# A change to a kernel

A Trainium2 kernel in Tile for eight cores. Each change is traced through the code before it is run; then its result is given, and at the end why.

## The inputs

From the reference program:

~~~python
kernel_name = 'mk_adaln_d2_jaxref_r4_6d753e'
~~~

The reference program's inputs, by name, type and shape, before any split over the cores:

~~~text
L0_attn_X: bfloat16 [2, 2048, 256]
L0_attn_W_q: bfloat16 [256, 256]
L0_attn_W_k: bfloat16 [256, 256]
L0_attn_W_v: bfloat16 [256, 256]
L0_attn_W_o: bfloat16 [256, 256]
L0_ffn_gate_w: bfloat16 [8, 256]
L0_ffn_expert_w: bfloat16 [8, 256, 256]
L0_c: bfloat16 [2, 256]
L0_wmod: bfloat16 [256, 1536]
L1_attn_key: bfloat16 [512, 4, 256]
L1_attn_value: bfloat16 [512, 4, 256]
L1_attn_u_w: bfloat16 [512, 256]
L1_attn_u_b: bfloat16 [512]
L1_attn_v_w: bfloat16 [512, 256]
L1_attn_v_b: bfloat16 [512]
L1_attn_o_w: bfloat16 [256, 512]
L1_attn_o_b: bfloat16 [256]
L1_attn_pos: bfloat16 [8, 511]
L1_attn_zero: bfloat16 [8, 1]
L1_attn_neg: bfloat16 [8, 511]
L1_ffn_ln_w: bfloat16 [256]
L1_ffn_Wg: bfloat16 [256, 8]
L1_ffn_bg: bfloat16 [8]
L1_ffn_W1a: bfloat16 [8, 256, 1024]
L1_ffn_b1a: bfloat16 [8, 1024]
L1_ffn_W1b: bfloat16 [8, 256, 1024]
L1_ffn_b1b: bfloat16 [8, 1024]
L1_ffn_W2: bfloat16 [8, 1024, 256]
L1_ffn_b2: bfloat16 [8, 256]
L1_c: bfloat16 [2, 256]
L1_wmod: bfloat16 [256, 1536]
~~~

## The kernel

This version passes the check below.

~~~python
import contextlib
import numpy as np
import ml_dtypes
import concourse.bass as bass
import concourse.tile as tile
from concourse import mybir
from concourse.kernels.custom_comms.mesh import tile_mesh_allgather_device, tile_mesh_alltoall_device
F32 = mybir.dt.float32
BF = mybir.dt.bfloat16
AF = mybir.ActivationFunctionType
OP = mybir.AluOpType
AX = mybir.AxisListType
RG = [list(range(8))]
NPBF = ml_dtypes.bfloat16
def input_shard_spec():
    hg = ("core_b", "hbm")
    return {
        "L0_attn_W_q": (hg, None),
        "L0_attn_W_k": (hg, None),
        "L0_attn_W_v": (hg, None),
    }
def _consts():
    perm = np.zeros((64, 3 * 128 + 64), np.float32)
    for h in range(4):
        for d in range(16):
            src = 16 * h + d
            rot_src = 16 * h + (d ^ 1)
            sgn = -1.0 if d % 2 == 0 else 1.0
            perm[src, 32 * h + d] = 1.0
            perm[rot_src, 32 * h + 16 + d] = sgn
            for r in range(2):
                perm[src, 128 + 32 * h + 16 * r + d] = 1.0
                perm[rot_src, 256 + 32 * h + 16 * r + d] = sgn
    perm[:, 384:] = np.eye(64)
    theta = 10000.0 ** (-2.0 * np.arange(8, dtype=np.float32) / 16)
    ang = np.arange(2048, dtype=np.float32)[None, :] * theta[:, None].astype(np.float32)
    cos, sin = np.cos(ang), np.sin(ang)
    tq = np.zeros((128, 2048), np.float32)
    tck = np.zeros((128, 2048), np.float32)
    tsk = np.zeros((128, 2048), np.float32)
    for h in range(4):
        for d in range(16):
            tq[32 * h + d] = cos[d // 2]
            tq[32 * h + 16 + d] = sin[d // 2]
            for r in range(2):
                tck[32 * h + 16 * r + d] = cos[d // 2]
                tsk[32 * h + 16 * r + d] = sin[d // 2]
    rope = np.stack([tq, tck, tsk], 1)
    ident = np.eye(128, dtype=np.float32)
    tri = (np.arange(128)[None, :] >= np.arange(128)[:, None]).astype(np.float32)
    tri4 = np.concatenate([tri, tri], 1)
    ones = np.ones((128, 128), np.float32)
    zz = np.zeros((128, 128), np.float32)
    c128 = np.concatenate([ident, tri4, ones, zz, ident, zz], 1)
    sel = np.zeros((8, 8 * 128 + 512), np.float32)
    for e in range(8):
        sel[e, e * 128 : (e + 1) * 128] = 1.0
        sel[e, 1024 + e * 64 : 1024 + (e + 1) * 64] = 1.0
    neg = -1e30 * (np.arange(128)[None, :] > np.arange(128)[:, None]).astype(np.float32)
    hsel = np.repeat(np.eye(4, dtype=np.float32), 32, 0)
    gd = np.concatenate([neg, neg.T, hsel], 1)
    rev = np.tile(8.0 - np.arange(8, dtype=np.float32), (128, 4))
    return perm, rope, c128, sel, rev, gd
def kernel(tc, ins, outs):
    nc = tc.nc
    V, S, G, T = nc.vector, nc.scalar, nc.gpsimd, nc.tensor
    out = outs[0]
    perm_np, rope_np, c128_np, sel_np, rev_np, gd_np = _consts()
    perm_d = nc.inline_tensor(perm_np.astype(NPBF), name="perm_c")
    rope_d = nc.inline_tensor(rope_np.astype(NPBF), name="rope_c")
    c128_d = nc.inline_tensor(c128_np.astype(NPBF), name="c128_c")
    sel_d = nc.inline_tensor(sel_np.astype(NPBF), name="sel_c")
    gd_d = nc.inline_tensor(gd_np.astype(NPBF), name="gd_c")
    rev_d = nc.inline_tensor(rev_np[:, :16].copy(), name="rev_c")
    pid_d = nc.inline_tensor((np.arange(8) // 4).astype(np.float32).reshape(8, 1), name="pid_c")
    pid = nc.sync.partition_id()
    with contextlib.ExitStack() as es:
        cp = es.enter_context(tc.sbuf_pool(name="cp", bufs=1))
        ps = es.enter_context(tc.psum_pool(name="ps", bufs=4))
        po = es.enter_context(tc.psum_pool(name="po", bufs=3))
        wk = es.enter_context(tc.sbuf_pool(name="wkb", bufs=1))
        ea = contextlib.ExitStack()
        ap = ea.enter_context(tc.sbuf_pool(name="ap", bufs=1))
        wa_ = ea.enter_context(tc.sbuf_pool(name="wka", bufs=2))
        def big(shape, dt=F32):
            return ps.tile(shape, dt, tag="S", name="psS")
        def gen(shape, dt=F32):
            return po.tile(shape, dt, tag="g", name="psG")
        def ld(eng, shape, src, name, dt=BF, pool=None):
            t = (pool or cp).tile(shape, dt, name=name)
            eng.dma_start(t[:], src)
            return t
        def bc(ap2, shape):
            return ap2.rearrange("p (a o) -> p a o", o=1).broadcast_to(shape)
        X = ins["L0_attn_X"]
        xb = X[bass.ds(pid // 4, 1)].rearrange("b (t p) d -> p (b t) d", p=128)
        def slot(tag, n=6144):
            return cp.tile([128, n], BF, tag=tag, name=tag)
        bh = slot("slot_bh", 8192)
        batch_x = bh[:, 0:4096].rearrange("p (a b) -> p a b", a=16)
        hT = bh[:, 4096:8192].rearrange("p (a b) -> p a b", a=2)
        rope = slot("slot_rope")[:, :].rearrange("p (a b) -> p a b", a=3)
        wmall = slot("slot_wm")
        wts = slot("slot_wts")
        wmv = [ins[f"L{l}_wmod"].rearrange("(k p) f -> p k f", p=128) for l in range(2)]
        cT = [ap.tile([128, 2, 2], BF, name=f"cT{l}") for l in range(2)]
        wm = [wmall[:, 3072 * l : 3072 * l + 3072].rearrange("p (a b) -> p a b", a=2) for l in range(2)]
        nc.sync.dma_start(batch_x[:, 0:4, :], xb[:, 0:4, :])
        for l in range(2):
            for b in range(2):
                nc.scalar.dma_start(cT[l][:, :, b : b + 1], ins[f"L{l}_c"][b].rearrange("(k p o) -> p k o", p=128, o=1))
        nc.gpsimd.dma_start(wm[0][:, :, 0:512], wmv[0][:, :, 0:512])
        c128 = ld(nc.sync, [128, 896], c128_d[:, :], "c128")
        wq = ld(nc.gpsimd, [64, 256], ins["L0_attn_W_q"][:, :], "wq", pool=ap)
        wkk = ld(nc.gpsimd, [64, 256], ins["L0_attn_W_k"][:, :], "wkk", pool=ap)
        wv = ld(nc.gpsimd, [64, 256], ins["L0_attn_W_v"][:, :], "wv", pool=ap)
        perm = ld(nc.sync, [64, 448], perm_d[:, :], "perm", pool=ap)
        gd = ld(nc.gpsimd, [128, 260], gd_d[:, :], "gd", pool=ap)
        pidp = ap.tile([128, 1], F32, name="pidp")
        nc.sync.dma_start(pidp[:], pid_d[bass.ds(pid, 1), :].to_broadcast([128, 1]))
        nc.sync.dma_start(rope[:, :, 0:512], rope_d[:, :, 0:512])
        for q in range(1, 4):
            nc.sync.dma_start(batch_x[:, 4 * q : 4 * q + 4, :], xb[:, 4 * q : 4 * q + 4, :])
            nc.sync.dma_start(rope[:, :, q * 512 : (q + 1) * 512], rope_d[:, :, q * 512 : (q + 1) * 512])
        nc.sync.dma_start(wm[0][:, :, 512:1536], wmv[0][:, :, 512:1536])
        nc.sync.dma_start(wm[1], wmv[1])
        xo = cp.tile([128, 2, 2, 256], BF, name="xo")
        xr = X.rearrange("b (j r p) d -> r p j b d", j=2, r=8)
        for j in range(2):
            nc.sync.dma_start(xo[:, j], xr[bass.ds(pid, 1)][0, :, j])
        sel = ld(nc.sync, [8, 1536], sel_d[:, :], "sel")
        wo = ld(nc.sync, [128, 2, 256], ins["L0_attn_W_o"].rearrange("(k p) d -> p k d", p=128), "wo", pool=ap)
        gw = ld(nc.sync, [8, 256], ins["L0_ffn_gate_w"][:, :], "gw", pool=ap)
        ew = wts[:, 0:4096].rearrange("p (e k h) -> p e k h", e=8, k=2)
        nc.sync.dma_start(ew, ins["L0_ffn_expert_w"].rearrange("e (k p) h -> p e k h", p=128))
        rev = ld(nc.sync, [128, 2, 8], rev_d[:, :].rearrange("p (a b) -> p a b", a=2), "rev", F32)
        uw = wts[:, 4096:5120].rearrange("p (k h) -> p k h", k=4)
        nc.sync.dma_start(uw, ins["L1_attn_u_w"].rearrange("(k p) h -> p k h", p=128))
        vw = wts[:, 5120:6144].rearrange("p (k h) -> p k h", k=4)
        nc.sync.dma_start(vw, ins["L1_attn_v_w"].rearrange("(k p) h -> p k h", p=128))
        ow = ld(nc.sync, [128, 2, 512], ins["L1_attn_o_w"].rearrange("(k p) h -> p k h", p=128), "ow", pool=ap)
        rows = ap.tile([16, 128], BF, name="rows")
        nc.sync.dma_start(rows[0:4], ins["L1_attn_u_b"].rearrange("(m p) -> m p", p=128))
        nc.sync.dma_start(rows[4:8], ins["L1_attn_v_b"].rearrange("(m p) -> m p", p=128))
        nc.sync.dma_start(rows[8:10], ins["L1_ffn_ln_w"].rearrange("(m p) -> m p", p=128))
        zpn = ap.tile([8, 3], BF, name="zpn")
        nc.sync.dma_start(zpn[:, 0:1], ins["L1_attn_zero"][:, :])
        nc.sync.dma_start(zpn[:, 1:2], ins["L1_attn_pos"][:, 0:1])
        nc.sync.dma_start(zpn[:, 2:3], ins["L1_attn_neg"][:, 0:1])
        ob = ld(nc.sync, [1, 256], ins["L1_attn_o_b"].rearrange("(o f) -> o f", o=1), "ob")
        bg = ld(nc.sync, [1, 8], ins["L1_ffn_bg"].rearrange("(o f) -> o f", o=1), "bg")
        wg = ld(nc.sync, [128, 2, 8], ins["L1_ffn_Wg"].rearrange("(k p) e -> p k e", p=128), "wg")
        b1 = ap.tile([128, 128], BF, name="b1")
        nc.sync.dma_start(b1[0:64], ins["L1_ffn_b1a"].rearrange("e (m p) -> (e m) p", p=128))
        nc.sync.dma_start(b1[64:128], ins["L1_ffn_b1b"].rearrange("e (m p) -> (e m) p", p=128))
        b2 = ld(nc.sync, [8, 256], ins["L1_ffn_b2"][:, :], "b2")
        w1a, w1b, w2 = [], [], []
        def load_expert(e, t):
            w1a.append(t[:, 0:2048].rearrange("p (k f) -> p k f", k=2))
            w1b.append(t[:, 2048:4096].rearrange("p (k f) -> p k f", k=2))
            w2.append(t[:, 4096:6144].rearrange("p (k f) -> p k f", k=8))
            nc.sync.dma_start(w1a[e], ins["L1_ffn_W1a"][e].rearrange("(k p) f -> p k f", p=128))
            nc.sync.dma_start(w1b[e], ins["L1_ffn_W1b"][e].rearrange("(k p) f -> p k f", p=128))
            nc.sync.dma_start(w2[e], ins["L1_ffn_W2"][e].rearrange("(k p) f -> p k f", p=128))
        ident = c128[:, 0:128]
        tri2 = c128[:, 128:384].rearrange("p (a b) -> p a b", a=2)
        ones = c128[:, 384:512]
        def idpad(k):
            return c128[:, 640 - 128 * k : 896 - 128 * k]
        half = cp.tile([128, 4], F32, name="half")
        V.memset(half[:], 0.5)
        econ = cp.tile([128, 2], F32, name="econ")
        V.memset(econ[:], float(np.e))
        mhalf = cp.tile([128, 4], F32, name="mhalf")
        V.memset(mhalf[:], -0.5)
        order = es.enter_context(contextlib.ExitStack())
        order.enter_context(tc.manual_schedule(engines={mybir.EngineType.DVE}))
        def ln_apply(dst, src, n, wkp, nm):
            for _ in ln_steps(dst, src, n, wkp, nm):
                pass
        def ln_steps(dst, src, n, wkp, nm):
            st = wkp.tile([128, n, 6], F32, name=f"st{nm}")
            mv = wkp.tile([128, n, 2], F32, name=f"mv{nm}")
            rs = wkp.tile([128, n], F32, name=f"rs{nm}")
            for i in range(n):
                V.bn_stats(st[:, i, :], src[:, i, :])
                V.bn_aggr(mv[:, i, :], st[:, i, :])
            V.tensor_scalar(rs[:], mv[:, :, 1], 1e-5, None, OP.add)
            G.tensor_tensor(rs[:], rs[:], mhalf[:, 0:n], OP.pow)
            yield 0
            for i in range(n):
                V.tensor_scalar(dst[:, i, :], src[:, i, :], mv[:, i, 0:1], rs[:, i : i + 1], OP.subtract, OP.mult)
        xns, lns = {}, {}
        def ln_stats(q):
            xns[q] = wa_.tile([128, 4, 256], BF, name="xn", bufs=2)
            lns[q] = ln_steps(xns[q], batch_x[:, 4 * q : 4 * q + 4, :], 4, wa_, "a")
            next(lns[q])
        def ln_finish(q):
            for _ in lns[q]:
                pass
        ln_stats(0)
        sil = []
        for l in range(2):
            th = ap.tile([128, 2, 2], F32, name=f"th{l}")
            S.activation(th[:], cT[l][:], AF.Tanh, scale=0.5)
            sf = ap.tile([128, 2, 2], F32, name=f"sf{l}")
            cf = ap.tile([128, 2, 2], F32, name=f"cf{l}")
            V.tensor_scalar(cf[:], cT[l][:], 0.5, None, OP.mult)
            V.scalar_tensor_tensor(sf[:], th[:], 1.0, cf[:], OP.add, OP.mult)
            sh = ap.tile([128, 2, 2], BF, name=f"sh{l}")
            V.tensor_copy(sh[:], sf[:])
            sl = ap.tile([128, 2, 2], BF, name=f"sl{l}")
            V.tensor_sub(sl[:], sf[:], sh[:])
            sil.append((sh, sl))
        modT = [cp.tile([128, 12, 2], F32, name=f"modT{l}") for l in range(2)]
        def mods(l, c0, c1):
            pm = gen([128, 12, 2])
            for ch in range(c0, c1):
                n = 0
                for k in range(2):
                    for part in sil[l]:
                        T.matmul(pm[:, ch, :], lhsT=wm[l][:, k, ch * 128 : (ch + 1) * 128], rhs=part[:, k, :],
                                 start=(n == 0), stop=(n == 3))
                        n += 1
            V.tensor_copy(modT[l][:, c0:c1, :], pm[:, c0:c1, :])
            for ch in (2, 8):
                if c0 <= ch < c1:
                    V.tensor_scalar(modT[l][:, ch : ch + 2, :], modT[l][:, ch : ch + 2, :], 1.0, None, OP.add)
            for ch in (4, 10):
                if c0 <= ch < c1:
                    g = modT[l][:, ch : ch + 2, :]
                    sgn = ap.tile([128, 2, 2], F32, name=f"sgn{l}{ch}")
                    mag = ap.tile([128, 2, 2], F32, name=f"mag{l}{ch}")
                    V.tensor_scalar(sgn[:], g, 0.0, 2.0, OP.is_ge, OP.mult)
                    V.tensor_scalar(mag[:], g, -1.0, 0.25, OP.mult, OP.max)
                    V.tensor_tensor(mag[:], mag[:], g, OP.max)
                    V.scalar_tensor_tensor(g, sgn[:], 1.0, mag[:], OP.subtract, OP.mult)
        mods(0, 0, 4)
        dm = ap.tile([128, 4], F32, name="dm")
        ma = ap.tile([128, 4], F32, name="ma")
        V.tensor_sub(dm[:], modT[0][:, 0:4, 1], modT[0][:, 0:4, 0])
        V.scalar_tensor_tensor(ma[:], dm[:], pidp[:, 0:1], modT[0][:, 0:4, 0], OP.mult, OP.add)
        wqT = ap.tile([128, 2, 448], BF, name="wqT")
        for k in range(2):
            pw = gen([128, 448])
            T.matmul(pw[:, 0:128], lhsT=wq[:, k * 128 : (k + 1) * 128], rhs=perm[:, 0:128], start=True, stop=True)
            T.matmul(pw[:, 128:384], lhsT=wkk[:, k * 128 : (k + 1) * 128], rhs=perm[:, 128:384], start=True, stop=True)
            T.matmul(pw[:, 384:448], lhsT=wv[:, k * 128 : (k + 1) * 128], rhs=perm[:, 384:448], start=True, stop=True)
            S.copy(wqT[:, k, :], pw[:])
        ln_finish(0)
        ln_stats(1)
        qT = ap.tile([128, 2048], BF, name="qT")
        kTm = ap.tile([128, 4, 2048], BF, name="kTm")
        fb = ap.tile([128, 8, 64], BF, name="fb")
        nm = ap.tile([128, 2, 16, 4], F32, name="nm")
        for lo in (512, 1024, 1536):
            G.memset(kTm[:, :, lo : lo + 512], 0.0)
        va = ap.tile([128, 16, 4, 17], BF, name="va")
        G.memset(va[:, :, :, 16:17], 1.0)
        for lo, hi in ((0, 512),):
            for h in range(4):
                S.copy(kTm[:, h, lo:hi].rearrange("p (a b) -> p a b", b=128), c128[:, 512:640].rearrange("p (o f) -> p o f", o=1).broadcast_to([128, (hi - lo) // 128, 128]))
        snd = [cp.tile([128, 8, 64], BF, name=f"snd{j}") for j in range(2)]
        rcv = [cp.tile([128, 8, 64], BF, name=f"rcv{j}") for j in range(2)]
        pnorm = {}
        def stage_a(q):
            sl = slice(q * 512, (q + 1) * 512)
            xn = xns[q]
            pts = []
            for k in range(2):
                pt = gen([128, 512], BF)
                for i in range(4):
                    T.transpose(pt[:, i * 128 : (i + 1) * 128], xn[:, i, k * 128 : (k + 1) * 128], ident)
                pts.append(pt)
            for k in range(2):
                if q == 0:
                    S.activation(hT[:, k, sl], pts[k][:], AF.Identity, bias=ma[:, k : k + 1], scale=ma[:, 2 + k : 3 + k])
                else:
                    V.tensor_scalar(hT[:, k, sl], pts[k][:], ma[:, 2 + k : 3 + k], ma[:, k : k + 1], OP.mult, OP.add)
            yield 1.8
            k1 = wa_.tile([128, 512], F32, name="k1", bufs=1)
            k2 = wa_.tile([128, 512], F32, name="k2", bufs=1)
            for r, dst in ((1, k1), (2, k2), (0, None)):
                pq = gen([128, 512])
                for k in range(2):
                    T.matmul(pq[:], lhsT=wqT[:, k, 128 * r : 128 * r + 128], rhs=hT[:, k, sl], start=(k == 0), stop=(k == 1))
                V.tensor_mul(dst[:] if dst is not None else qT[:, sl], pq[:], rope[:, r, sl])
                if r == 2:
                    kc = wa_.tile([128, 512], BF, name="kc", bufs=2)
                    V.tensor_add(kc[:], k1[:], k2[:])
                yield 0.6
            pv = gen([128, 4, 64])
            for i in range(4):
                t = 4 * q + i
                for k in range(2):
                    T.matmul(pv[:, i, :], lhsT=hT[:, k, t * 128 : (t + 1) * 128], rhs=wqT[:, k, 384:448], start=(k == 0), stop=(k == 1))
            if q == 0:
                S.copy(va[:, 4 * q : 4 * q + 4, :, 0:16], pv[:].rearrange("p i (h d) -> p i h d", h=4))
            else:
                V.tensor_copy(va[:, 4 * q : 4 * q + 4, :, 0:16], pv[:].rearrange("p i (h d) -> p i h d", h=4))
            for h in range(4):
                V.tensor_copy(kTm[32 * h : 32 * h + 32, h, sl], kc[32 * h : 32 * h + 32, :])
            ready_a.add(q)
            if q < 3:
                ln_finish(q + 1)
            if q < 2:
                ln_stats(q + 2)
            if q == 1:
                G.memset(fb[:], 0.0)
            sqs = []
            for src in (qT[:, sl], kc[:]):
                sq = wa_.tile([128, 512], BF, name="sq", bufs=2)
                V.tensor_mul(sq[:], src, src)
                sqs.append(sq)
            yield 2.6
            pn = gen([128, 2, 4, 4])
            for i in range(2):
                for t in range(4):
                    T.matmul(pn[:, i, t, :], lhsT=sqs[i][:, t * 128 : (t + 1) * 128], rhs=gd[:, 256:260], start=True, stop=True)
            V.tensor_copy(nm[:, :, 4 * q : 4 * q + 4, :], pn[:])
            yield 0.8
        def guard():
            nx = ap.tile([128, 2, 4], BF, name="nx")
            V.tensor_reduce(nx[:], nm[:].rearrange("p i t h -> p i h t"), AX.X, OP.max)
            yield 0.6
            pn = gen([4, 2, 128], BF)
            for i in range(2):
                T.transpose(pn[:, i, :], nx[:, i, :], ident)
            n2 = ap.tile([4, 2], F32, name="n2")
            V.tensor_reduce(n2[:], pn[:], AX.X, OP.max)
            npd = ap.tile([4, 1], BF, name="npd")
            V.tensor_tensor(npd[:], n2[:, 0:1], n2[:, 1:2], OP.mult)
            yield 1.2
            pn = gen([128, 1])
            T.matmul(pn[:], lhsT=ones[0:4, :], rhs=npd[:], start=True, stop=True)
            okf = ap.tile([128, 1], F32, name="okf")
            V.tensor_scalar(okf[:], pn[:], 2.0 * 16.0 * 3600.0, None, OP.is_le)
            flg = ap.tile([128, 1], mybir.dt.int32, name="flg")
            V.tensor_scalar(flg[:], okf[:], -1.0, 1.0, OP.mult, OP.add)
            flags.append(flg)
            yield 0.6
        def true_max(qc):
            mn = wa_.tile([128, 4, 4], BF, name="mn", bufs=1)
            mc = wa_.tile([128, 5], F32, name="mc")
            pt = gen([4, 512], BF)
            for i in range(4):
                qt = 4 * qc + i
                for h in range(4):
                    nch = qt // 4 + 1
                    for c in range(nch):
                        nk = min(512, (qt + 1) * 128 - 512 * c)
                        sp = gen([128, 512])
                        full = nk - 128 if c == nch - 1 else nk
                        qs = qT[:, qt * 128 : (qt + 1) * 128]
                        if full:
                            T.matmul(sp[:, 0:full], lhsT=qs, rhs=kTm[:, h, 512 * c : 512 * c + full], start=True, stop=True)
                        if full < nk:
                            T.matmul(sp[:, full:nk], lhsT=qs, rhs=kTm[:, h, qt * 128 : (qt + 1) * 128], start=True, stop=False)
                            T.matmul(sp[:, full:nk], lhsT=ident, rhs=gd[:, 0:128], start=False, stop=True)
                        V.tensor_reduce(mc[:, c : c + 1], sp[:, 0:nk], AX.X, OP.max)
                    V.tensor_reduce(mc[:, 4:5], mc[:, 0:nch], AX.X, OP.max)
                    V.tensor_scalar(mn[:, i, h : h + 1], mc[:, 4:5], -1.0, None, OP.mult)
                T.transpose(pt[:, i * 128 : (i + 1) * 128], mn[:, i, :], ident)
            mT = wa_.tile([4, 512], BF, name="mTq", bufs=1)
            V.tensor_copy(mT[:], pt[:])
            return mT
        LAG = 3
        def attn(chunks, mTs=None, dsts=None, done=None):
            pend = []
            o = {}
            def pv(item):
                qc, kt, h, q0, pT, first, last = item
                if first:
                    o[qc] = gen([128, 4, 4, 17]) if mTs else po.tile([128, 4, 4, 17], F32, tag="o", name="psO", bufs=1)
                for qt in range(q0, 4 * qc + 4):
                    T.matmul(o[qc][:, qt - 4 * qc, h, :], lhsT=pT[:, (qt - q0) * 128 : (qt - q0 + 1) * 128], rhs=va[:, kt, h, :],
                             start=(first and qt == q0), stop=(kt == qt), skip_group_check=True)
                if last:
                    rc = wa_.tile([128, 4, 4], F32, name="rc")
                    V.reciprocal(rc[:], o[qc][:, :, :, 16])
                    dst = dsts[qc // 2]
                    for i in range(4):
                        V.tensor_tensor(dst[:, (qc % 2) * 4 + i, :].rearrange("p (h d) -> p h d", h=4), o[qc][:, i, :, 0:16],
                                        bc(rc[:, i, :], [128, 4, 16]), OP.mult)
                    if done:
                        done(qc)
            for qc in chunks:
                mT = mTs(qc) if mTs else None
                n = 4 * qc + 4
                for kt in range(n):
                    q0 = max(kt, 4 * qc)
                    w = (4 * qc + 4 - q0) * 128
                    for h in range(4):
                        sp = gen([128, 512]) if mTs else big([128, 512])
                        diag = kt >= 4 * qc
                        if diag:
                            T.matmul(sp[:, 0:128], lhsT=ident, rhs=gd[:, 128:256], start=True, stop=False, skip_group_check=True)
                        T.matmul(sp[:, 0:w], lhsT=kTm[:, h, kt * 128 : (kt + 1) * 128], rhs=qT[:, q0 * 128 : q0 * 128 + w],
                                 start=not diag, stop=(mT is None), skip_group_check=True)
                        if mT is not None:
                            T.matmul(sp[:, 0:w], lhsT=sel[0:4, h * 128 : (h + 1) * 128], rhs=mT[:, 512 - w : 512], start=False, stop=True,
                                     skip_group_check=True)
                        pT = wa_.tile([128, 512], BF, tag="pTf" if mTs else "pT", name="pT", bufs=2 if mTs else 6)
                        S.activation(pT[:, 0:w], sp[:, 0:w], AF.Exp, scale=0.25)
                        pend.append((qc, kt, h, q0, pT, kt == 0 and h == 0, kt == n - 1 and h == 3))
                        if len(pend) > LAG:
                            pv(pend.pop(0))
                        yield None
            while pend:
                pv(pend.pop(0))
        def exchange(j):
            tile_mesh_alltoall_device(tc, rcv[j][:], snd[j][:], replica_groups=RG)
        def tr_group(blocks, dst):
            n = len(blocks)
            c = dst.shape[-1]
            for i in range(0, n, 8):
                g = min(8, n - i)
                pt = gen([128, 8, c], BF)
                for q in range(g):
                    blk = blocks[i + q]
                    r = blk.shape[0]
                    T.transpose(pt[:, q, :], blk, ident[0:r, 0:r])
                V.tensor_copy(dst[:, i : i + g, :], pt[:, 0:g, :])
                yield 1.2
        woT = cp.tile([128, 4, 128], BF, name="woT")
        ewT = cp.tile([128, 32, 128], BF, name="ewT")
        uwT = cp.tile([128, 8, 128], BF, name="uwT")
        vwT = cp.tile([128, 8, 128], BF, name="vwT")
        owT = cp.tile([128, 8, 128], BF, name="owT")
        gwT = cp.tile([128, 2, 8], BF, name="gwT")
        rT = cp.tile([128, 10], F32, name="rT")
        rTh = cp.tile([128, 10], F32, name="rTh")
        b1T = cp.tile([128, 2, 8, 8], F32, name="b1T")
        mixd = cp.tile([128, 4, 3, 128], BF, name="mixd")
        mbc = [cp.tile([128, 6, 2, 256], BF, name=f"mbc{l}") for l in range(2)]
        def prep_bcast(l, c):
            dgs = []
            for b in range(2):
                for k in range(2):
                    dg = wa_.tile([128, 128], BF, name="dg", bufs=8)
                    V.tensor_scalar(dg[:], ident, modT[l][:, 2 * c + k, b : b + 1], None, OP.mult)
                    dgs.append(dg)
            yield 1.8
            pg = gen([128, 2, 256])
            for b in range(2):
                for k in range(2):
                    T.matmul(pg[:, b, k * 128 : (k + 1) * 128], lhsT=ones, rhs=dgs[2 * b + k][:], start=True, stop=True)
            V.tensor_copy(mbc[l][:, c], pg[:])
        def prep0():
            yield from tr_group([wo[:, ke, kd * 128 : (kd + 1) * 128] for kd in range(2) for ke in range(2)], woT[:])
            marks.add("p_wo")
            yield from tr_group([gw[:, k * 128 : (k + 1) * 128] for k in range(2)], gwT[:])
            mods(0, 4, 12)
            yield 1.5
            for c in (2, 3, 4):
                yield from prep_bcast(0, c)
            marks.add("p_bc0")
            yield from prep_bcast(0, 5)
            marks.add("p_bc0b")
            yield from tr_group([ew[:, e, kf, kh * 128 : (kh + 1) * 128] for e in range(8) for kh in range(2) for kf in range(2)], ewT[:])
            marks.add("p_ew")
        def prep1():
            mods(1, 0, 12)
            yield 1.5
            for c in (0, 1):
                yield from prep_bcast(1, c)
            marks.add("p_bc1")
            yield from tr_group([vw[:, m, kh * 128 : (kh + 1) * 128] for kh in range(2) for m in range(4)], vwT[:])
            yield from tr_group([uw[:, m, kh * 128 : (kh + 1) * 128] for kh in range(2) for m in range(4)], uwT[:])
            pt = gen([128, 10], BF)
            T.transpose(pt[:], rows[0:10, :], ident[0:10, 0:10])
            V.tensor_copy(rT[:], pt[:])
            V.tensor_scalar(rTh[:], rT[:], 0.5, None, OP.mult)
            marks.add("p_uv")
            yield from prep_bcast(1, 2)
            marks.add("p_bc1b")
            pc = gen([128, 4, 3])
            for m in range(4):
                T.matmul(pc[:, m, :], lhsT=sel[:, 1024 + m * 128 : 1024 + (m + 1) * 128], rhs=zpn[:], start=True, stop=True)
            coef = ap.tile([128, 4, 3], F32, name="coef")
            V.tensor_copy(coef[:], pc[:])
            for m in range(4):
                for j in range(3):
                    V.tensor_scalar(mixd[:, m, j, :], ident, coef[:, m, j : j + 1], None, OP.mult)
            yield 1.0
            marks.add("p_mix")
            yield from tr_group([ow[:, me, kf * 128 : (kf + 1) * 128] for kf in range(4) for me in range(2)], owT[:])
            marks.add("p_ow")
            for c in (3, 4, 5):
                yield from prep_bcast(1, c)
            pt = gen([128, 128], BF)
            T.transpose(pt[:], b1[:], ident)
            V.tensor_copy(b1T[:].rearrange("p a b c -> p (a b c)"), pt[:])
        marks = set()
        sides = []
        clock = [0.0]
        def step_side(sd):
            g = sd[1]
            try:
                r = next(g)
            except StopIteration:
                sides.remove(sd)
                return
            if isinstance(r, str):
                sd[2] = r
            else:
                sd[0] = clock[0] + r
        def run_ready():
            for sd in list(sides):
                n = 0
                while sd in sides and sd[0] <= clock[0] and n < 20:
                    if sd[2] is not None:
                        if sd[2] not in marks:
                            break
                        sd[2] = None
                    step_side(sd)
                    n += 1
        def advance():
            live = [sd for sd in sides if sd[2] is None or sd[2] in marks]
            assert live, [sd[2] for sd in sides]
            clock[0] = max(clock[0], min(sd[0] for sd in live))
            run_ready()
        def add_side(g, delay=0.0):
            sides.append([clock[0] + delay, g, None])
        def flush(key=None):
            while sides and (key is None or key not in marks):
                advance()
        def load_some(items):
            for e, tag, n in items:
                load_expert(e, slot(tag, n))
        ready_a = set()
        flags = []
        def ln_mod(src, l, cs, nm):
            h = wk.tile([128, 2, 256], BF, name=f"h{nm}")
            yield from ln_steps(h, src, 2, wk, "b")
            V.tensor_mul(h[:], h[:], mbc[l][:, cs + 1])
            V.tensor_add(h[:], h[:], mbc[l][:, cs])
            return h
        def evac(j, d, p):
            if j == 0:
                V.tensor_copy(d, p)
            else:
                S.copy(d, p)
        def transp_pe(h):
            pt = gen([128, 2, 256], BF)
            for k in range(2):
                for b in range(2):
                    T.transpose(pt[:, k, b * 128 : (b + 1) * 128], h[:, b, k * 128 : (k + 1) * 128], ident)
            return pt
        def meansq(h):
            ss = wk.tile([128, 2], F32, name="ss")
            junk = wk.tile([128, 256], BF, name="junk")
            for b in range(2):
                V.scalar_tensor_tensor(junk[:], h[:, b, :], 1.0 / 256, h[:, b, :], OP.mult, OP.mult, accum_out=ss[:, b : b + 1])
            return ss
        def first_max(lg, nm):
            mx = wk.tile([128, 2], F32, name=f"mx{nm}")
            V.tensor_reduce(mx[:], lg[:], AX.X, OP.max)
            msk = wk.tile([128, 2, 8], F32, name=f"msk{nm}")
            V.tensor_tensor(msk[:], lg[:], bc(mx[:], [128, 2, 8]), OP.is_ge)
            V.tensor_mul(msk[:], msk[:], rev[:])
            m2 = wk.tile([128, 2], F32, name=f"m2{nm}")
            V.tensor_reduce(m2[:], msk[:], AX.X, OP.max)
            oh = wk.tile([128, 2, 8], F32, name=f"oh{nm}")
            V.tensor_tensor(oh[:], rev[:], bc(m2[:], [128, 2, 8]), OP.is_equal)
            return mx, oh
        dres = {}
        def chain(j):
            pt = gen([128, 2, 256], BF)
            for k in range(2):
                for b in range(2):
                    T.transpose(pt[:, k, b * 128 : (b + 1) * 128], rcv[j][:, 4 * b + 2 * k : 4 * b + 2 * k + 2, :], ident)
            aT = wk.tile([128, 2, 256], BF, name="aT")
            evac(j, aT[:], pt[:])
            yield 1.0
            if j == 0:
                yield "p_wo"
            pj = gen([128, 2, 256])
            for b in range(2):
                for k in range(2):
                    T.matmul(pj[:, b, :], lhsT=aT[:, k, b * 128 : (b + 1) * 128], rhs=woT[:, 2 * k : 2 * k + 2, :], start=(k == 0), stop=(k == 1))
            if j == 0:
                yield "p_bc0"
            x1 = wk.tile([128, 2, 256], F32, name="x1")
            V.tensor_mul(x1[:], pj[:], mbc[0][:, 2])
            V.tensor_add(x1[:], x1[:], xo[:, j])
            h2 = yield from ln_mod(x1, 0, 3, "2")
            yield 5.5
            pt = transp_pe(h2)
            h2T = wk.tile([128, 2, 256], BF, name="h2T")
            evac(j, h2T[:], pt[:])
            yield 1.0
            pl = gen([128, 2, 8])
            for b in range(2):
                for k in range(2):
                    T.matmul(pl[:, b, :], lhsT=h2T[:, k, b * 128 : (b + 1) * 128], rhs=gwT[:, k, :], start=(k == 0), stop=(k == 1))
            lg = wk.tile([128, 2, 8], F32, name="lg0")
            V.tensor_copy(lg[:], pl[:])
            _, oh = first_max(lg, "a")
            ohb = wk.tile([128, 2, 8], BF, name="ohb")
            V.tensor_copy(ohb[:], oh[:])
            yield 2.0
            pm_ = gen([8, 256], BF)
            for b in range(2):
                T.transpose(pm_[:, b * 128 : (b + 1) * 128], ohb[:, b, :], ident)
            mT = wk.tile([8, 256], BF, name="mT")
            V.tensor_copy(mT[:], pm_[:])
            yield 0.8
            if j == 0:
                yield "p_ew"
            pf = gen([128, 2, 256])
            pbs = {}
            def pb_(e):
                pbs[e] = gen([128, 256])
                T.matmul(pbs[e][:], lhsT=sel[:, e * 128 : (e + 1) * 128], rhs=mT[:], start=True, stop=True)
            hes = {}
            pb_(0)
            for b in range(2):
                for k in range(2):
                    T.matmul(pf[:, b, :], lhsT=h2T[:, k, b * 128 : (b + 1) * 128], rhs=idpad(k), start=(b == 0 and k == 0), stop=False, skip_group_check=True)
            yield 0.3
            for e in range(9):
                if e < 8:
                    hes[e] = wk.tile([128, 2, 256], BF, name="he", bufs=3)
                    V.tensor_tensor(hes[e][:], h2T[:], pbs[e][:].rearrange("p (o f) -> p o f", o=1).broadcast_to([128, 2, 256]), OP.mult)
                if e < 7:
                    pb_(e + 1)
                if e > 0:
                    for b in range(2):
                        for k in range(2):
                            T.matmul(pf[:, b, :], lhsT=hes[e - 1][:, k, b * 128 : (b + 1) * 128], rhs=ewT[:, 4 * (e - 1) + 2 * k : 4 * (e - 1) + 2 * k + 2, :],
                                     start=False, stop=(e == 8 and k == 1), skip_group_check=True)
                yield 0.75
            x2 = wk.tile([128, 2, 256], F32, name="x2")
            if j == 0:
                yield "p_bc0b"
            V.tensor_mul(x2[:], pf[:], mbc[0][:, 5])
            V.tensor_add(x2[:], x2[:], x1[:])
            if j == 0:
                yield "p_bc1"
            h3 = yield from ln_mod(x2, 1, 0, "3")
            ms = meansq(h3)
            r = wk.tile([128, 2], F32, name="r3")
            G.tensor_tensor(r[:], ms[:], half[:, 0:2], OP.pow)
            yield 0
            V.tensor_scalar(r[:], r[:], 1e-8, None, OP.add)
            V.reciprocal(r[:], r[:])
            xq = wk.tile([128, 2, 256], BF, name="xq")
            for b in range(2):
                V.tensor_scalar(xq[:, b, :], h3[:, b, :], r[:, b : b + 1], None, OP.mult)
            base = wk.tile([128, 2, 256], F32, name="base")
            if j == 0:
                yield 3.0
                yield "p_bc1b"
            nc.gpsimd.tensor_mul(base[:], h3[:], mbc[1][:, 2])
            nc.gpsimd.tensor_add(base[:], base[:], x2[:])
            yield 5.0 if j == 0 else 8.0
            pt = transp_pe(xq)
            xqT = wk.tile([128, 2, 256], BF, name="xqT")
            evac(j, xqT[:], pt[:])
            yield 1.0
            if j == 0:
                yield "p_uv"
            uT = wk.tile([128, 4, 256], BF, name="uT", bufs=1)
            vT = wk.tile([128, 4, 256], BF, name="vT", bufs=1)
            for (dst, wT, boff) in ((vT, vwT, 4), (uT, uwT, 0)):
                for mp in range(2):
                    pu = gen([128, 2, 256])
                    th = wk.tile([128, 2, 256], BF, name="th")
                    av = wk.tile([128, 2, 256], BF, name="av")
                    for mm in range(2):
                        m = 2 * mp + mm
                        for k in range(2):
                            T.matmul(pu[:, mm, :], lhsT=wT[:, 4 * k + m, :], rhs=xqT[:, k, :], start=(k == 0), stop=(k == 1))
                    for mm in range(2):
                        m = 2 * mp + mm
                        if j == 0:
                            S.activation(th[:, mm, :], pu[:, mm, :], AF.Tanh, bias=rTh[:, boff + m : boff + m + 1], scale=0.5)
                            V.tensor_scalar(av[:, mm, :], pu[:, mm, :], rT[:, boff + m : boff + m + 1], None, OP.add)
                        else:
                            S.activation(dst[:, m, :], pu[:, mm, :], AF.Silu, bias=rT[:, boff + m : boff + m + 1])
                    if j == 0:
                        V.scalar_tensor_tensor(dst[:, 2 * mp : 2 * mp + 2, :], th[:], 1.0, av[:], OP.add, OP.mult)
                    yield 1.0
            uy = wk.tile([128, 4, 256], BF, name="uy", bufs=1)
            if j == 0:
                yield "p_mix"
            for mp in range(2):
                py = gen([128, 2, 256])
                for mm in range(2):
                    m = 2 * mp + mm
                    v0, v1 = vT[:, m, 0:128], vT[:, m, 128:256]
                    T.matmul(py[:, mm, 0:128], lhsT=mixd[:, m, 0, :], rhs=v0, start=True, stop=False)
                    T.matmul(py[:, mm, 0:128], lhsT=mixd[:, m, 2, :], rhs=v1, start=False, stop=True)
                    T.matmul(py[:, mm, 128:256], lhsT=mixd[:, m, 0, :], rhs=v1, start=True, stop=False)
                    T.matmul(py[:, mm, 128:256], lhsT=mixd[:, m, 1, :], rhs=v0, start=False, stop=True)
                V.scalar_tensor_tensor(uy[:, 2 * mp : 2 * mp + 2, :], py[:], 0.25 if j == 0 else 1.0, uT[:, 2 * mp : 2 * mp + 2, :], OP.mult, OP.mult)
                yield 0.6
            yield 0.6
            if j == 0:
                yield "p_ow"
            pz = gen([128, 2, 256])
            for b in range(2):
                for m in range(4):
                    T.matmul(pz[:, b, :], lhsT=uy[:, m, b * 128 : (b + 1) * 128], rhs=owT[:, 2 * m : 2 * m + 2, :], start=(m == 0), stop=False)
                T.matmul(pz[:, b, :], lhsT=ones[0:1, :], rhs=ob[:], start=False, stop=True)
            x3 = wk.tile([128, 2, 256], F32, name="x3", bufs=2)
            V.tensor_mul(x3[:], pz[:], mbc[1][:, 2])
            V.tensor_add(x3[:], x3[:], base[:])
            if j == 0:
                yield "prep"
            h4 = yield from ln_mod(x3, 1, 3, "4")
            ms = meansq(h4)
            r4 = wk.tile([128, 2], F32, name="r4")
            V.tensor_scalar(r4[:], ms[:], float(np.finfo(np.float32).eps), None, OP.add)
            G.tensor_tensor(r4[:], r4[:], mhalf[:, 0:2], OP.pow)
            yield 0
            xn = wk.tile([128, 2, 256], BF, name="xnm")
            for b in range(2):
                V.tensor_scalar(xn[:, b, :], h4[:, b, :], r4[:, b : b + 1], None, OP.mult)
            yield 8.5
            pt = transp_pe(xn)
            xmT = wk.tile([128, 2, 256], BF, name="xmT", bufs=2)
            for k in range(2):
                if j == 0:
                    V.tensor_scalar(xmT[:, k], pt[:, k], rT[:, 8 + k : 9 + k], None, OP.mult)
                else:
                    S.mul(xmT[:, k], pt[:, k], rT[:, 8 + k : 9 + k])
            dres[j] = [x3, xmT, None, None]
            marks.add(f"xm{j}")
            yield 1.2
            pl = gen([128, 2, 8])
            for b in range(2):
                for k in range(2):
                    T.matmul(pl[:, b, :], lhsT=xmT[:, k, b * 128 : (b + 1) * 128], rhs=wg[:, k, :], start=(k == 0), stop=False)
                T.matmul(pl[:, b, :], lhsT=ones[0:1, :], rhs=bg[:], start=False, stop=True)
            lg = wk.tile([128, 2, 8], F32, name="lg")
            V.tensor_copy(lg[:], pl[:])
            m1, oh1 = first_max(lg, "b")
            lgm = wk.tile([128, 2, 8], F32, name="lgm")
            V.scalar_tensor_tensor(lgm[:], oh1[:], -1e30, lg[:], OP.mult, OP.add)
            m2, oh2 = first_max(lgm, "c")
            df = wk.tile([128, 2], F32, name="df")
            V.tensor_sub(df[:], m2[:], m1[:])
            wa = wk.tile([128, 2], F32, name="wa")
            G.tensor_tensor(wa[:], econ[:], df[:], OP.pow)
            yield 0
            V.tensor_scalar(wa[:], wa[:], 1.0, None, OP.add)
            V.reciprocal(wa[:], wa[:])
            wb = wk.tile([128, 2], F32, name="wb")
            V.tensor_scalar(wb[:], wa[:], -1.0, 1.0, OP.mult, OP.add)
            we = wk.tile([128, 2, 8], F32, name="we", bufs=2)
            V.tensor_tensor(oh1[:], oh1[:], bc(wa[:], [128, 2, 8]), OP.mult)
            V.tensor_tensor(oh2[:], oh2[:], bc(wb[:], [128, 2, 8]), OP.mult)
            V.tensor_add(we[:], oh1[:], oh2[:])
            web = wk.tile([128, 2, 8], BF, name="web")
            V.tensor_copy(web[:], we[:])
            yield 5.5
            pm_ = gen([8, 256], BF)
            for b in range(2):
                T.transpose(pm_[:, b * 128 : (b + 1) * 128], web[:, b, :], ident)
            weT = wk.tile([8, 256], BF, name="weT")
            V.tensor_copy(weT[:], pm_[:])
            yield 0.8
            pa = gen([128, 2, 256])
            for b in range(2):
                T.matmul(pa[:, b, :], lhsT=weT[:, b * 128 : (b + 1) * 128], rhs=b2[:], start=True, stop=True)
            acc = wk.tile([128, 2, 256], F32, name="acc", bufs=2)
            evac(j, acc[:], pa[:])
            dres[j][2] = we
            dres[j][3] = acc
            marks.add(f"acc{j}")
        def moe(j):
            x3, xmT, _, _ = dres[j]
            hhs, pys = {}, {}
            def second(e, n):
                if n == 0:
                    pys[e] = po.tile([128, 2, 256], F32, tag="o", name="psY", bufs=1)
                b, f0 = n // 4, 2 * (n % 4)
                for f in (f0, f0 + 1):
                    T.matmul(pys[e][:, b, :], lhsT=hhs[e][:, f, b * 128 : (b + 1) * 128], rhs=w2[e][:, f, :], start=(f == 0), stop=(f == 7))
                if n == 7:
                    we, acc = dres[j][2], dres[j][3]
                    for b in range(2):
                        V.scalar_tensor_tensor(acc[:, b, :], pys[e][:, b, :], we[:, b, e : e + 1], acc[:, b, :], OP.mult, OP.add)
            todo = []
            for e in range(8):
                hhs[e] = bp.tile([128, 8, 256], BF, name="hh", bufs=3)
                for f in range(8):
                    fs = slice(f * 128, (f + 1) * 128)
                    pab = big([128, 2, 256])
                    for wi, w in enumerate((w1a[e], w1b[e])):
                        for k in range(2):
                            T.matmul(pab[:, wi, :], lhsT=w[:, k, fs], rhs=xmT[:, k, :], start=(k == 0), stop=(k == 1))
                    sa = bp.tile([128, 256], BF, name="sa", bufs=3)
                    S.activation(sa[:], pab[:, 0, :], AF.Silu, bias=b1T[:, 0, e, f : f + 1])
                    V.scalar_tensor_tensor(hhs[e][:, f, :], pab[:, 1, :], b1T[:, 1, e, f : f + 1], sa[:], OP.add, OP.mult)
                    todo.append((e, f))
                    if len(todo) > 10:
                        if f"acc{j}" not in marks:
                            yield f"acc{j}"
                        second(*todo.pop(0))
                    yield 0.79
            for it in todo:
                second(*it)
        ov = out.rearrange("b (j r p) d -> p b j r d", j=2, r=8)
        def emit(j):
            x3, _, _, acc = dres[j]
            x4 = bp.tile([128, 2, 256], BF, name="x4")
            V.tensor_mul(acc[:], acc[:], mbc[1][:, 5])
            V.tensor_add(x4[:], acc[:], x3[:])
            ev = bp.tile([128, 8, 2, 256], BF, name="ev")
            tile_mesh_allgather_device(tc, ev[:].rearrange("p r b d -> p r (b d)"), x4[:].rearrange("p b d -> p (b d)"), "R p f -> S p R f", replica_groups=RG)
            for b in range(2):
                nc.sync.dma_start(ov[:, b, j], ev[:, :, b, :])
        def load_some(items):
            for e, tag, n in items:
                load_expert(e, slot(tag, n))
        def weave_moe(j):
            for m in moe(j):
                if isinstance(m, str):
                    while m not in marks:
                        advance()
                else:
                    clock[0] += m
                run_ready()
        def run(g):
            for _ in g:
                pass
        run(stage_a(0))
        at = attn(range(4), None, snd)
        EARLY = 54
        def units(n):
            for _ in range(n):
                next(at)
        run(stage_a(1))
        units(16)
        run(stage_a(2))
        run(stage_a(3))
        run(guard())
        order.close()
        units(32)
        run(prep0())
        units(EARLY - 48)
        unsafe = nc.values_load(flags[0][0:1, 0:1], min_val=0, max_val=1)
        with tc.If(unsafe > 0):
            for qc in range(4):
                run(attn([qc], true_max, [snd[0], fb]))
        exchange(0)
        load_some([(0, "slot_w0", 6144), (1, "slot_rope", 6144), (2, "slot_bh", 8192)])
        run(prep1())
        load_some([(3, "slot_wm", 6144), (4, "slot_wts", 6144)])
        run(chain(0))
        for _ in at:
            pass
        V.copy_predicated(snd[1][:].rearrange("p a b -> p (a b)"), flags[0][:].broadcast_to([128, 512]), fb[:].rearrange("p a b -> p (a b)"))
        exchange(1)
        ea.close()
        bp = es.enter_context(tc.sbuf_pool(name="bp", bufs=1, reuse_waits="tile"))
        for e in range(5, 8):
            load_expert(e, bp.tile([128, 6144], BF, name=f"late{e}"))
        add_side(chain(1), 0.0)
        weave_moe(0)
        flush("xm1")
        emit(0)
        weave_moe(1)
        emit(1)
~~~

## The check

Each version is built for the chip and then run in the instruction-level simulator with its race detector on. The run must end, and the outputs must be finite and agree with the reference within bounds. A version can fail by a data race, a semaphore race, a deadlock, NaN or inf, wrong values, a read of memory that it has not written, or a refusal by the build. The simulator fills memory that was never written with NaN and refuses most reads of bytes that still belong to an earlier tile. Tile gives a tile its slot at its first write; tiles of one tag take their slots in the order in which the code first writes them, while other ready work may be reordered; a deadlock over slots is found when the kernel is built.

## Change 1, to the kernel above

~~~diff
--- before.py
+++ after.py
@@ -76,8 +76,8 @@
     pid = nc.sync.partition_id()
     with contextlib.ExitStack() as es:
         cp = es.enter_context(tc.sbuf_pool(name="cp", bufs=1))
-        ps = es.enter_context(tc.psum_pool(name="ps", bufs=4))
-        po = es.enter_context(tc.psum_pool(name="po", bufs=3))
+        ps = es.enter_context(tc.psum_pool(name="ps", bufs=3))
+        po = es.enter_context(tc.psum_pool(name="po", bufs=4))
         wk = es.enter_context(tc.sbuf_pool(name="wkb", bufs=1))
         ea = contextlib.ExitStack()
         ap = ea.enter_context(tc.sbuf_pool(name="ap", bufs=1))
@@ -840,17 +840,21 @@
         run(guard())
         order.close()
         units(32)
+        units(4)
         run(prep0())
-        units(EARLY - 48)
         unsafe = nc.values_load(flags[0][0:1, 0:1], min_val=0, max_val=1)
         with tc.If(unsafe > 0):
             for qc in range(4):
                 run(attn([qc], true_max, [snd[0], fb]))
         exchange(0)
         load_some([(0, "slot_w0", 6144), (1, "slot_rope", 6144), (2, "slot_bh", 8192)])
-        run(prep1())
+        marks.update(("p_wo", "p_bc0", "p_ew", "p_bc0b"))
+        rest = prep1()
+        for r in chain(0):
+            while isinstance(r, str) and r not in marks:
+                if next(rest, None) is None:
+                    marks.add("prep")
         load_some([(3, "slot_wm", 6144), (4, "slot_wts", 6144)])
-        run(chain(0))
         for _ in at:
             pass
         V.copy_predicated(snd[1][:].rearrange("p a b -> p (a b)"), flags[0][:].broadcast_to([128, 512]), fb[:].rearrange("p a b -> p (a b)"))
~~~

### Trace

1. The diff, in order.
 - `ps` goes from `bufs=4` to 3 (tag `S`); `po` goes from 3 to 4 (tag `g`; tag `o` keeps `bufs=1`).
 - `units(EARLY - 48)`, six attention units after `prep0`, becomes `units(4)` before `prep0`.
 - `run(prep1())` moves from before the loads into slots `slot_wm` and `slot_wts` into a generator `rest`, stepped on demand from inside `chain(0)`. A `marks.update` precedes it, and "prep" is added when `rest` ends.
 - The loads of experts 3 and 4 now follow `chain(0)`.

2. PSUM space. Tag `S` takes 3 banks, `g` takes 4 and `o` takes 1, which is 8 in all. The Trainium skill's PSUM page gives 8 banks of 2 KiB per partition. The largest `g` tile, `[128, 2, 256]` in F32, is 2048 bytes, and `[128, 8, 128]` in BF is also 2048. The pools fit exactly.

3. Can three `S` banks lock? In `attn` each unit takes one `big`, writes it by matmuls and reads it once by `S.activation(pT...)` in the same unit. `pend` holds `pT`, with 6 buffers, and never `sp`. In `moe`, `pab` is read by the activation and the `scalar_tensor_tensor` in the same trip. Here one live tile at a time in program order, with buffers free for its readers' outputs, needs one bank, so three suffice.

4. Does `snd[0]` hold all of qc 0 and 1 before `exchange(0)`? The unit counts are 16 for qc 0 (4 kt by 4 h) and 32 for qc 1 (8 by 4), so qc 1's last item is number 48. With `LAG = 3`, unit 4 appends a fourth item and pops item 1, so unit n pops item n-3. Item 48 is popped in unit 51. The calls are `units(16)`, `units(32)` and `units(4)`, 52 in all. Unit 51 therefore runs the `last` branch with `dst = dsts[qc // 2]` = `snd[0]`, columns 4 to 7. Unit 52 pops item 49 and opens `o[2]`. The margin is one unit, and the exchange reads a complete tile.

5. The state at the `tc.If`. At unit 52, `o[2]` holds the single `o` bank and three `pT` tiles wait; after 54 units the same kinds of tile would be live. Inside the block, `attn` with `true_max` takes its accumulator with `gen`, its scores with `gen` and its weights under `pTf`, so it needs neither the `o` bank nor `pT`. In `true_max`, `pt` plus one `sp` occupy two `g` banks; later `o[qc]` plus one `sp` do. Four banks hold them. The block rewrites `snd[0]` after unit 51's writes in traced order, and Tile orders these writes and the exchange's read.

6. Units 49 to 52 belong to qc 2, kt 0, h 0 to 3. They read `qT` columns 1024 to 1535 and `kTm` columns 0 to 127, written by `stage_a(2)` and by `stage_a(0)` over the zeros from `S.copy`, all run earlier. `va[:, 0]` also comes from `stage_a(0)`, and its column 16 from the earlier `G.memset`. Those reads find data.

7. Moving `prep0` after them: it reads `wo`, `gw`, `ew`, `wm[0]` and `modT[0]`, none of which attention writes. Its marks `p_wo`, `p_bc0`, `p_bc0b` and `p_ew` are all added before `run(prep0())` returns, so `marks.update` adds nothing untrue.

8. The interleave by hand. `chain(0)` yields 1.0, then "p_wo", "p_bc0" and "p_ew", and "p_bc0b"; each is in `marks`, so `rest` stays unstarted. At "p_bc1" the while loop calls `next(rest, None)`: the first call runs `mods(1, 0, 12)` and returns 1.5, and the next ones run `prep_bcast(1, 0)` and `prep_bcast(1, 1)`. The mark is added on the call that resumes after `mbc[1][:, 1]` is written, and that call goes on to the first `tr_group` yield. Only then does `ln_mod(x2, 1, 0, "3")` read `mbc[1]` rows 0 and 1. The writes precede the reads.

9. Middle trips. The next string is "p_bc1b", which in `prep1` lies after "p_uv". Stepping reaches it through the `vwT`, `uwT`, `rT` and `rTh` writes. `base` then reads `mbc[1][:, 2]`, which is written. "p_uv" is already present. "p_mix" advances through `coef` and `mixd`; "p_ow" advances through four `tr_group` blocks in one group of eight into `owT`.

10. Last trip. Is "prep" ever added, or does the loop spin? `rest` yields only numbers (1.8, 1.2, 1.5, 1.0), never None, so the default None appears only at exhaustion. That follows `prep_bcast` for rows 3, 4 and 5 and the `b1T` copy, and the branch adds "prep". Then `ln_mod(x3, 1, 3, "4")` reads rows 3 and 4. `chain(0)` cannot end without meeting this yield, so no part of `prep1` is left untraced when `ea.close()` frees `coef`, `rows` and `b1`.

11. Does a `g` tile stay live across a string at which `rest` takes `g` banks? At "p_bc1", `pf` has been read into `x2`. At "p_bc1b" nothing is held. At "p_mix" the `pu` tiles are consumed, at "p_ow" the `py` tiles, and at "prep" `pz` has gone into `x3`. Within `prep1`, every `pt`, `pg`, `pm` and `pc` is copied out before its next yield. The chain's own peak in traced order is `pf` and `pbs[e]`, two of four. No cycle over slots forms.

12. The moved expert loads. `slot("slot_wm")` and `slot("slot_wts")` reuse one-buffer tags whose old tiles feed `mods(1, ...)`, `uw` and `vw`. All those reads are in `rest`, exhausted by step 10, before the new tiles are written. Loading ahead of the old readers does not occur. `load_expert` still appends in the order 0, 1, 2, 3, 4, then 5 to 7, so `w1a[e]` matches its index.

13. Other shared tags. `dg` has 8 buffers and four are live per call; the chain's tiles sit in `wk` under names that `prep1` does not use. The chain's `sel` reads and the `zpn` matmul only read. The rest of `at` runs after the chain, as before, needing `o` and `S`, which neither generator takes.

14. Weighing: the bank sum is exact, every mark follows its data, and no `g` bank is held across a switch. The riskiest new access is the exchange's read of `snd[0]` with 52 units, closed by `if len(pend) > LAG:` popping item 48 in unit 51. The forecast is that the version passes.

Verdict before the run: it passes the check (chance of passing: 93 in 100).

### Result

The version passed the check.

## Why change 1 passed

A near version read memory that it had not written, or went out of bounds:

~~~text
concourse.bass_interp.WorkerFailure: Worker process crashed during simulation: 7 (exit code 1)
Worker 7 raised RuntimeError: Attempt to read data for sbuf tensor snd0_293 (id: 63) accessed memory that's uninitialized
~~~

From that version to this one:

~~~diff
--- before.py
+++ after.py
@@ -841,4 +841,5 @@
         order.close()
         units(32)
+        units(4)
         run(prep0())
         unsafe = nc.values_load(flags[0][0:1, 0:1], min_val=0, max_val=1)
~~~

The easiest place to break is `exchange(0)`, which sends all of `snd[0]`. `attn` fills `snd[0]` only in the `if last:` branch, once for qc 0 (columns 0 to 3) and once for qc 1 (columns 4 to 7).

The code's rule decides the case: `if len(pend) > LAG:` with `LAG = 3` makes unit n pop item n-3. qc 0 and qc 1 have 16 and 32 items, so item 48, the last of qc 1, is popped in unit 51. The calls `units(16)`, `units(32)` and the added `units(4)` make 52 units, all before the exchange.

The near version lacks `units(4)`. It stops at unit 48 with item 45 popped and items 46 to 48 pending, so qc 1's division is traced only by `for _ in at:`, after the exchange. The block under `tc.If(unsafe > 0)` would write `snd[0]`, but only when taken. The message, a read of uninitialized memory in `snd0_293`, names the buffer; that the bytes are columns 4 to 7 is likely, as it gives no columns.

The moved `prep1` holds as well: each string that `chain(0)` yields is stepped in `rest` until its mark is added, and "prep" is added only when `rest` is exhausted.

On a chip. No chip run of this version is shown, and a pass in the simulator leaves that open.

The trace in hindsight. The forecast was right, and step 4 decided it: 52 units against the 51 needed.

Step 5 is false in "later `o[qc]` plus one `sp` do". With `pTf` at 2 buffers, the third `pT` waits for item 1's matmuls, traced after the fourth `sp`, so two `sp` and `o[qc]` need three banks. Four still hold them.

Step 9 is false in '"p_mix" advances through `coef` and `mixd`': those are traced in the step that adds "p_bc1b", and the "p_mix" step traces the `owT` group. It is also false in "four `tr_group` blocks": there are eight. Its `vwT` write is likewise traced earlier, in the call that adds "p_bc1"; that same call also writes `mbc[1][:, 1]` before it adds the mark, where step 8 has the call resume after that write. The order still holds.

The result settles that the build finds no slot deadlock with 3 and 4 banks, and that the simulator refuses no read on the path run.

To carry over. When a software-pipelined generator is cut into counted pieces around a send, add the lag to the item count of the last producer, and check that the pieces before the send reach that unit.
